# A change to a kernel

A Trainium2 kernel in raw Bass. Each change is traced through the code before it is run; then its result is given, and at the end why.

## The inputs

From the reference program:

~~~python
kernel_name = 'mk_conv_attn_hybrid_d2_conv_nchw128_r2_8d187c'
~~~

The reference program's inputs, by name, type and shape:

~~~text
x: float32 [4, 64, 32, 32]
L0_conv_gamma: float32 [64]
L0_conv_beta: float32 [64]
L0_conv_W_in: float32 [256, 64]
L0_conv_conv_w: float32 [128, 1, 4]
L0_conv_conv_b: float32 [128]
L0_conv_W_x: float32 [36, 128]
L0_conv_W_dt: float32 [128, 4]
L0_conv_b_dt: float32 [128]
L0_conv_A_log: float32 [128, 16]
L0_conv_D_skip: float32 [128]
L0_conv_W_out: float32 [64, 128]
L0_conv_W_p: float32 [64, 64]
L0_conv_b_p: float32 [64]
L0_conv_s1: float32 [1]
L0_conv_s2: float32 [1]
L1_attn_Wq: float32 [64, 64]
L1_attn_Wk: float32 [64, 64]
L1_attn_Wv: float32 [64, 64]
L1_ffn_ffn_w1: float32 [33, 19, 64, 256]
L1_ffn_ffn_b1: float32 [33, 19, 256]
L1_ffn_ffn_w2: float32 [33, 19, 256, 64]
L1_ffn_ffn_b2: float32 [33, 19, 64]
L1_ffn_wq: float32 [33, 19, 64, 64]
L1_ffn_wk: float32 [33, 19, 64, 64]
L1_ffn_wv: float32 [33, 19, 64, 64]
L1_ffn_wo: float32 [33, 19, 64, 64]
L1_ffn_attn_mask: bool [33, 19]
L1_ffn_ffn_mask: bool [33, 19]
~~~

## The kernel

This version passes the check below. Parts that the changes do not touch are left out, as marked.

~~~python
import concourse.bass as bass
from concourse import mybir
from contextlib import ExitStack
FP32 = mybir.dt.float32
BF16 = mybir.dt.bfloat16
I32 = mybir.dt.int32
U32 = mybir.dt.uint32
U8 = mybir.dt.uint8
ALU = mybir.AluOpType
ACT = mybir.ActivationFunctionType
AX = mybir.AxisListType
B, C, L = 4, 64, 1024
DI, NS, DR = 128, 16, 4
NSEQ = 2 * B
NSTEP, NOPS, HID = 33, 19, 256
XW = L + 4
HALF = 512
T2C = 2 * L
VW = 66
EPS = 1e-5
SCALE = float(C) ** -0.5
IDN, PAIR, CEN, MEAN, CAUS, SELV, IOTA, PERM = 0, 128, 256, 384, 512, 640, 672, 744
# ... lines 23 to 38 left out
        def sem(name):
            return ctx.enter_context(nc.semaphore(tag + name))
# ... lines 41 to 58 left out
        for sem, count in counts:
            eng.sem_inc(sem, count)
    def prime_pe(self, pe):
        for sem, count in ((self.q_full, 4), (self.k_full, 4), (self.v_full, 4), (self.s_full, 2 * self.GRP),
                           (self.turned, 4 * self.GRP), (self.o_full, self.GRP)):
            pe.sem_inc(sem, count)
    def prime_act(self, act):
        for sem, count in ((self.q_out, 4), (self.v_act, 2), (self.p_done, 2 * self.GRP), (self.pts_act, 2 * self.GRP), (self.rb_out, self.GRP)):
            act.sem_inc(sem, count)
    def prime_dve(self, dve):
        for sem, count in ((self.k_out, 4), (self.v_dve, 2), (self.nm_done, 2 * self.GRP), (self.pts_dve, 2 * self.GRP),
                           (self.rc_done, self.GRP), (self.o_out, self.GRP)):
# ... lines 71 to 154 left out
    def pe_turn(self, pe, k, g, r):
        nc = self.nc
        pe.wait_ge(self.p_done, 2 * (self.GRP * k + g) + r + 1)
        if g == 0 and r == 0 and not self.causal:
            pe.wait_ge(self.q_out, 4 * k + 4)
            pe.wait_ge(self.k_out, 4 * k + 4)
        for h, (a, m) in enumerate(self.halves(g)):
            if r == 0 and not (self.small(g) and self.small(g - 1)):
                atleast(pe, self.pts_act, self.evacs_done(k, g))
            if r == 0 and self.small(g - 1):
                atleast(pe, self.pts_dve, self.evacs_done(k, g))
            if r == 1 and self.small(g):
                atleast(pe, self.pts_act, self.evacs_done(k, g))
            if r == 1 and not self.small(g):
                pe.wait_ge(self.pts_dve, self.evacs_done(k, g) + len(self.halves(g)))
            o = self.turn_start(g, r)
            for j in range(a, a + m, 128):
                last = nc.tensor.transpose(self.pt[:, o + j:o + j + 128], self.p[g % 2][r][:, j:j + 128],
                                           self.w["cst"][:, IDN:IDN + 128])
            last.then_inc(self.turned, 1)
    def pe_values(self, pe, k, g, early=None):
        nc, p, bank = self.nc, g // 8, (self.ob, self.rb)[g % 2]
# ... lines 177 to 271 left out
        bank = (self.ob, self.rb)[g % 2]
# ... lines 273 to 298 left out
def build_all(nc, w, inp, scr, out):
    ctx = ExitStack()
    with ctx:
        def sb(name, shape, dt=FP32):
# ... lines 303 to 305 left out
        def sem(name):
            return ctx.enter_context(nc.semaphore(name))
        POOLED = (1, 4, 6, 8, 10, 12, 14)
        NP = len(POOLED)
        NHH, NHC, NCC, NDA, NDB, LAG = 4, 3, 4, 3, 2, 3
        LAST, UNITS, SKIP_AT, AHEAD = NSEQ - 1, NS * NSEQ, 8, 1
        u2_all = sb("u2_all", [DI, 2 * L])
        u2 = [u2_all[:, i * L:(i + 1) * L] for i in range(2)]
# ... lines 314 to 318 left out
        dtu = [dtu_all[:, i * L:(i + 1) * L] for i in range(2)]
        yg = [sb(f"yg_{i}", [DI, L]) for i in range(2)]
        bc3 = [sb(f"bc3_{i}", [128, L], BF16) for i in range(2)]
        bcf = sb("bcf", [32, L])
        da = [sb(f"da_{i}", [DI, L]) for i in range(NDA)]
        hh_all = sb("hh_all", [DI, NHH * L])
        hh = [hh_all[:, i * L:(i + 1) * L] for i in range(NHH)]
        hc = [sb(f"hc_{i}", [DI, L]) for i in range(NHC)]
        cc = [sb(f"cc_{i}", [DI, L]) for i in range(NCC)]
        bb = [sb(f"bb_{i}", [DI, L]) for i in range(2 if NP else 0)]
        dbu = [sb(f"dbu_{i}", [DI, L]) for i in range(NDB if NP else 0)]
        ex, rl = sb("ex", [DI, L]), sb("rl", [DI, L])
        pb = [ps(f"pb_{i}", [DI, L]) for i in range(2)]
        px = [ps(f"px_{h}", [128, HALF]) for h in range(2)]
        py = ps("py", [DI, L])
# ... lines 334 to 336 left out
        px_full = [sem(f"px_full{h}") for h in range(2)]
        px_free = [sem(f"px_free{h}") for h in range(2)]
        u_done, hi_done, mid_done, lo_done, bcf_done = (
            sem("u_done"), sem("hi_done"), sem("mid_done"), sem("lo_done"), sem("bcf_done"))
        g_done, d_read, e_done, one_done, lost_done, ln_done, dt_done, dtu_done = (
            sem("g_done"), sem("d_read"), sem("e_done"), sem("one_done"), sem("lost_done"),
            sem("ln_done"), sem("dt_done"), sem("dtu_done"))
        scr_in = sem("scr_in")
        c_in = [sem(f"c_in{i}") for i in range(NCC)]
        bb_in = [sem(f"bb_in{i}") for i in range(2)]
        ident, xs = w["cst"][:, IDN:IDN + 128], w["xs"]
        def half(h):
            return slice(h * HALF, (h + 1) * HALF)
# ... lines 350 to 359 left out
        X, GATE, BC, BHI, BMID, DT, ADD = range(1, 8)
        def full(s, piece):
            if s == 0:
                return {X: 1, DT: 2, ADD: 3}[piece]
# ... lines 364 to 374 stand in the diff
            return full(2 * b + 3, ADD) + 1 if b < B - 1 else full_gate(LAST) + 1
        def freed(s):
            return 1 + 2 * (s - 1) + outs_before(s - 1) if s else 0
        def freed_out(b):
            return freed(2 * b + 3) + 2 if b < B - 1 else freed(NSEQ)
        cst = w["cst"]
        nat = gate[1][:, :].rearrange("p (s c) -> p s c", c=128)
        NCA, NCB, NBC, NO, NP_, NQ, NK, NV = range(8)
        nat2 = da[1][:, 0:512].rearrange("p (s c) -> p s c", c=128)
        win, win_gates = yg[0][:, 0:2 * C].rearrange("p (j c) -> p j c", j=2), yg[0][:, C:3 * C]
        nat_x, nat_dt, conv_w, a_log = da[1][0:DR, 512:640], yg[0][:, 256:260], yg[0][:, 260:264], yg[0][:, 264:280]
        vecs, svec = yg[0][0:6, 384:512], yg[0][0:2, 512:640]
        wdtT = yg[0][0:DR, 640:768]
        wpg, wpT = yg[0][:, 768:896], yg[0][:, 896:1024]
        sval = sb("sval", [2, 1])
        mixed_done, wp_out = sem("mixed_done"), sem("wp_out")
# ... lines 391 to 402 stand in the diff
        x_in = [sem(f"x_in{p}") for p in range(2)]
        scaled, turned, turn_out, s_spread, vec_used = sem("scaled"), sem("turned"), sem("turn_out"), sem("s_spread"), sem("vec_used")
        a_exp, stats_done, aggr_done, pair_done, gn_chain = (
            sem("a_exp"), sem("stats_done"), sem("aggr_done"), sem("pair_done"), sem("gn_chain"))
        gsd_done, grs_done, z0_done, dev_done, sq_done, var_done = (
            sem("gsd_done"), sem("grs_done"), sem("z0_done"), sem("dev_done"), sem("sq_done"), sem("var_done"))
# ... lines 409 to 415 stand in the diff
        xst, vv_at = w["xst"], (B + 2) * XW
        small = gate[0]
        bufs = {"qt": u2_all, "kt": dt_all, "vv": xs[:, vv_at:vv_at + T2C].rearrange("p (g r c) -> p g r c", g=T2C // 128, r=2),
                "p": [[bb[0], bb[1]], [dbu[0], dbu[1]]], "pts": [[da[0], da[1]], [cc[0], cc[1]]],
# ... lines 420 to 436 left out
        def bank(t, h):
            return t[:, h * HALF:(h + 1) * HALF]
# ... lines 439 to 486 left out
        def run(eng, state, attend, feed, select=None):
# ... lines 488 to 521 left out
                    step()
# ... lines 523 to 528 stand in the diff
            if s == 0:
                pe.wait_ge(lo_set, h + 1)
                pe.wait_ge(hi_set, h + 1)
# ... lines 532 to 537 stand in the diff
        def pe_bc(pe, s, h):
            pe.wait_ge(u_done, 2 * s + h + 1)
# ... lines 540 to 552 stand in the diff
        def pe_bc_less_mid(pe, s, h):
            pe.wait_ge(mid_done, 2 * s + h + 1)
            nc.tensor.matmul(bc_at(s, h), w["less"][:, 1, :], bc3[s % 2][:, half(h)], start=False, stop=True,
                             skip_group_check=True).then_inc(px_full[h] if s else bc0_full[h], 1)
        def pe_dt(pe, s, h):
# ... lines 558 to 563 stand in the diff
            pe.wait_ge(ln_done, 2 * s + h + 1)
# ... lines 565 to 571 stand in the diff
                pe.wait_ge(px_free[h], freed(NSEQ))
# ... lines 573 to 575 left out
                last = nc.tensor.matmul(px[h][part(t), :], w["wg"][rows, q % 2, rows], xs[rows, at:at + HALF], start=True, stop=True)
# ... lines 577 to 587 left out
        def pe_sum(pe, u):
            if u < 0:
                return
            q, n = divmod(u, NS)
            pe.wait_ge(hc_done, u + 1)
# ... lines 593 to 603 stand in the diff
                                     start=False, stop=False, skip_group_check=True)
        def pe_out_early(pe, b):
            for h in range(2):
                pe.wait_ge(px_free[h], freed_out(b))
# ... lines 608 to 614 left out
        def pe_out_late(pe, b):
            to = part(b % 2)
            for r in range(2):
                pe.wait_ge(y_free, 2 * (2 * b + 1) + r + 1)
                for s in range(2):
                    for t in range(2):
                        last = nc.tensor.matmul(px[t][to, :], w["wo"][part(t), part(r)], yg[s][part(t), half(r)],
                                                start=False, stop=(r == 1 and s == 1), skip_group_check=True)
                        if r == 1 and s == 1:
# ... lines 624 to 640 stand in the diff
            if n == 2:
                pe.wait_ge(vec_in, 16 * 6)
            if n == 3:
                pe.wait_ge(act_w_in, 16 * 8)
            if n == WDT + 1:
                pe.wait_ge(mixed_done, 7)
            atleast(pe, turn_out, n - 1)
            if n == WDT:
                pe.wait_ge(turn_out, 4)
                nc.tensor.matmul(turn_at(n), nat_x, wdtT, start=True, stop=True).then_inc(turned, 1)
                return
            src, rows, to, _ = turns[n]
            if n == len(turns) - 1:
                pe.wait_ge(s_spread, 2)
# ... lines 655 to 680 stand in the diff
                if c < 2:
                    pe.wait_ge(g_done, 2 * LAST + c + 1)
# ... lines 683 to 693 left out
            nc.tensor.matmul(mid[c], w["wp"][:, :], w["xm2"][:, col(c)], start=True, stop=True).then_inc(map_full, 1)
# ... lines 695 to 701 left out
            nc.tensor.matmul(qk[c][0], w["wq1"][:, :], zq[:, col(c)], start=True, stop=True).then_inc(at.q_full, 1)
            nc.tensor.matmul(qk[c][1], w["wk1"][:, :], zq[:, col(c)], start=True, stop=True).then_inc(at.k_full, 1)
# ... lines 704 to 707 left out
                last = nc.tensor.matmul(v_at[m][:, j * 128:(j + 1) * 128], zq[:, g * 128:(g + 1) * 128], w["wv1"][:, :],
                                        start=True, stop=True)
# ... lines 710 to 809 left out
        def _(pe):
# ... lines 811 to 813 left out
            pe_pair(pe, 0)
            for h in range(2):
# ... lines 816 to 849 stand in the diff
                pe_b(pe, u + 1)
                pe_sum(pe, u - LAG)
                for h in range(2):
                    if q < LAST:
# ... lines 854 to 867 left out
                    if q % 2 == 0 and q > 0:
                        if n == 13 and h == 0:
                            pe_out_early(pe, q // 2 - 1)
                        if n == 14 and h == 0:
# ... lines 872 to 877 stand in the diff
            pe_first_pair(pe, NS)
# ... lines 879 to 949 left out
        def act_x(act, s, h):
            act.wait_ge(px_full[h], full(s, X))
            if s >= 2:
                act.wait_ge(hc_used, 2 * (NS * (s - 2) + SKIP_AT) + 2)
# ... lines 954 to 965 stand in the diff
        def act_lo(act, s, h):
            act.wait_ge(px_full[h], full(s, BMID))
            nc.scalar.activation(bc3[s % 2][96:128, half(h)], px[h][96:128, :], ACT.Copy).then_inc(lo_done, 1)
            act.wait_ge(lo_done, 2 * s + h + 1)
            act.sem_inc(px_free[h], 1)
        def act_dt(act, s, h):
            act.wait_ge(px_full[h], full(s, DT))
            nc.scalar.activation(ex[:, half(h)], px[h][:, :], ACT.Abs, bias=w["bdt"][:, :])
            nc.scalar.activation(rl[:, half(h)], px[h][:, :], ACT.Relu, bias=w["bdt"][:, :]).then_inc(d_read, 1)
        def act_one(act, s, h):
            act.wait_ge(d_read, 2 * s + h + 1)
            nc.scalar.activation(ex[:, half(h)], ex[:, half(h)], ACT.Exp, scale=-1.0).then_inc(e_done, 1)
            act.wait_ge(e_done, 2 * s + h + 1)
            nc.scalar.activation(px[h][:, :], ex[:, half(h)], ACT.Identity, bias=w["mone"][:, :], scale=-1.0).then_inc(one_done, 1)
# ... lines 980 to 991 stand in the diff
            atleast(act, y_free, 2 * (q - 2) + h + 1)
            nc.scalar.activation(gate[q % 2][:, half(h)], px[h][:, :], ACT.Silu).then_inc(g_done, 1)
        def act_exp(act, u):
# ... lines 995 to 1009 left out
                to = da[k % NDA]
# ... lines 1011 to 1016 stand in the diff
            act.sem_inc(px_free[h], 1)
# ... lines 1018 to 1078 left out
        def act_feed(act, k, ka, e, n, b):
            for c in range(NCH):
                for r in range(2):
                    act.wait_ge(z1_full, 4 * (NCH * k + c) + r + 1)
                    if r == 0:
                        act.wait_ge(z2_full, NCH * k + c - 1)
# ... lines 1085 to 1090 stand in the diff
            act.dma_start(nat_x, inp["W_x"][0:DR, :]).then_inc(act_w_in, 16)
            act.dma_start(nat_dt, inp["W_dt"]).then_inc(act_w_in, 16)
            act.preload_act_table_set("natural_log_exp_and_others")
# ... lines 1094 to 1099 left out
            def square(p, h):
                act.wait_ge(dev_done, 2 * p + h + 1)
# ... lines 1102 to 1108 stand in the diff
            def group(p):
                act.wait_ge(gn_chain, 3 * p + 3)
                nc.scalar.activation(gdev[:, p:p + 1], gdev[:, p:p + 1], ACT.Ln, bias=w["eps"][:, :]).then_inc(gsd_done, 1)
                act.wait_ge(gsd_done, p + 1)
                nc.scalar.activation(grs[:, p:p + 1], gdev[:, p:p + 1], ACT.Exp, scale=-0.5).then_inc(grs_done, 1)
            def raised(h):
                act.wait_ge(zn_done, h + 1)
                if h == 0:
                    act.wait_ge(turn_out, 3)
                    act.wait_ge(pad_set, 1)
                nc.scalar.activation(xs[C:128, 4 + h * HALF:4 + (h + 1) * HALF], zn[0][0:C, half(h)], ACT.Identity,
                                     bias=w["bet"][0:C, :], scale=w["gam"][0:C, :]).then_inc(hi_set, 1)
# ... lines 1121 to 1149 stand in the diff
                q, n = divmod(u, NS)
                if u == 0 or n != AHEAD + 1:
# ... lines 1152 to 1154 left out
                for h in range(2):
                    if q < LAST:
# ... lines 1157 to 1169 left out
                        if n == 11 + h:
                            act_dt_out(act, q + 1, h)
                    if n == 2:
# ... lines 1173 to 1178 stand in the diff
                act_q(act, c)
            for r in range(2):
# ... lines 1181 to 1237 left out
        def dve_lost(dve, s, h):
            dve.wait_ge(one_done, 2 * s + h + 1)
            nc.vector.scalar_tensor_tensor(ex[:, half(h)], px[h][:, :], 1.0, ex[:, half(h)],
                                           ALU.add, ALU.add).then_inc(lost_done, 1)
        def dve_dtu(dve, s, h):
# ... lines 1243 to 1254 stand in the diff
                dve.wait_ge(dtu_done, 2 * q + 2)
            if pooled(u):
                dve.wait_ge(pooled_done, pool_count(u) + 1)
                decay, drive = pb[u % 2], dbu[pool_count(u) % NDB]
            else:
                k = own_count(u)
# ... lines 1261 to 1263 left out
                decay, drive = da[k % NDA], pb[u % 2]
            dve.wait_ge(da_done, u + 1)
            atleast(dve, hc_done, u - NHH + 1)
# ... lines 1267 to 1272 stand in the diff
                    for t in range(2):
                        dve.wait_ge(px_full[t], full_out(q // 2 - 1))
                nc.vector.tensor_tensor(yg[q % 2][:, half(h)], py[:, half(h)], gate[q % 2][:, half(h)], ALU.mult).then_inc(y_free, 1)
        def dve_turned(dve, n):
# ... lines 1277 to 1286 stand in the diff
            here = slice(p, p + 1)
            dve.wait_ge(pair_done, p + 1)
            nc.vector.tensor_tensor(gdev[:, here], mv[:, p, 0:1], pg[p][:, 0:1], ALU.subtract).then_inc(gn_chain, 1)
            nc.vector.tensor_copy(gm[:, here], pg[p][:, 0:1]).then_inc(gn_chain, 1)
            dve.wait_ge(gn_chain, 3 * p + 1)
            nc.vector.scalar_tensor_tensor(gdev[:, here], gdev[:, here], gdev[:, here], pg[p][:, 1:2], ALU.mult, ALU.add).then_inc(gn_chain, 1)
        def dve_normed(dve, p, h):
            dve.wait_ge(grs_done, p + 1)
            dve.wait_ge(gn_chain, 3 * p + 3)
            at = p * L + h * HALF
            nc.vector.tensor_scalar(z0[p][:, half(h)], w["xst"][:, at:at + HALF], gm[:, p:p + 1], grs[:, p:p + 1],
# ... lines 1298 to 1303 stand in the diff
            if h == 0:
                dve.wait_ge(turn_out, 3)
                dve.wait_ge(pad_set, 1)
            nc.vector.tensor_scalar(xs[0:C, 3 + h * HALF:3 + (h + 1) * HALF], zn[0][0:C, half(h)], w["gam"][0:C, :], w["bet"][0:C, :],
                                    ALU.mult, ALU.add).then_inc(lo_set, 1)
# ... lines 1309 to 1320 stand in the diff
            nc.vector.tensor_tensor(mid[c], mid[c], sd_at(c), ALU.mult).then_inc(za_done, 1)
            dve.wait_ge(za_done, c + 1)
            nc.vector.scalar_tensor_tensor(t1[:, col(c)], mid[c], w["bp"][:, :], xst[:, col(c)], ALU.add, ALU.add).then_inc(t1_done, 1)
# ... lines 1324 to 1420 left out
        @block.vector
# ... lines 1422 to 1428 stand in the diff
            dve.wait_ge(win_in, 16 * 3)
            for slot, lo, hi in ((NCA, 3, 2), (NCB, 1, 0)):
# ... lines 1431 to 1469 stand in the diff
                    dve_y(dve, q - 1)
# ... lines 1471 to 1480 stand in the diff
                dve_k(dve, c)
# ... lines 1482 to 1578 left out
        def _(pool):
# ... lines 1580 to 1605 left out
            nc.gpsimd.tensor_scalar(svec, svec, sval[:, :], None, ALU.mult).then_inc(s_spread, 1)
            pool.wait_ge(cst_in, 16)
            nc.gpsimd.tensor_scalar(w["less"][:, 0, :], cst[:, IDN:IDN + 128], -1.0, None, ALU.mult).then_inc(sel_done, 1)
# ... lines 1609 to 1622 stand in the diff
                for i, at in ((0, IDN + C * k), (1, PERM)):
                    for r in range(2):
                        nc.gpsimd.tensor_scalar(w["skip"][rows, i, C * r:C * r + C], cst[rows, at:at + C],
# ... lines 1626 to 1633 stand in the diff
                pool_drive(pool, u + 2)
# ... lines 1635 to 1686 left out
        def sp_b(sp, u):
# ... lines 1688 to 1690 left out
            if n < 3:
                sp.wait_ge(scr_in, 16 * (q + 1))
            atleast(sp, pooled_done, k - 1)
# ... lines 1694 to 1702 stand in the diff
            for i, name in ((0, "conv_b"), (1, "b_dt"), (2, "D_skip")):
                sp.dma_start(vecs[i:i + 1, :], inp[name].rearrange("(a d) -> a d", a=1)).then_inc(vec_in, 16)
            for i, name in ((3, "gamma"), (4, "beta"), (5, "b_p")):
# ... lines 1706 to 1728 stand in the diff
                    sp_scratch(sp, q + 1)
            sp.wait_ge(y_free, 2 * LAST)
# ... lines 1731 to 1760 left out
        for name, shape in scan_only.items():
# ... lines 1762 to 1789 left out
    arrays, inp = {}, {}
# ... lines 1791 to 1802 left out
~~~

## The check

Each version is built for the chip and then run in the instruction-level simulator with its race detector on. The run must end, and the outputs must be finite and agree with the reference within bounds. A version can fail by a data race, a semaphore race, a deadlock, NaN or inf, wrong values, a read of memory that it has not written, or a refusal by the build. The simulator fills memory that was never written with NaN and refuses most reads of bytes that still belong to an earlier tile. The race detector takes semaphore waits and drains, with what follows from them, as order. Queue order serves between TensorE's matmuls and transposes, except in the row-tile case below; on another engine it does not order a compute instruction's write after an earlier compute instruction's read, whatever the distance. It also counts as data races, when nothing orders them, two engines on one PSUM bank and 32-partition quadrant, reads included; two matmuls from different row tiles of one tiling mode into one bank and quadrant; and two Pool instructions in which different Q7 cores both read or both write the same 16 partitions, the cores being counted from each operand's start partition. A wait on an engine's compute instruction covers its earlier compute instructions. Most reads of SBUF or PSUM bytes last written under another tensor's name are refused, padding included.

## Change 1, to the kernel above

~~~diff
--- before.py
+++ after.py
@@ -364,11 +364,6 @@
             return 3 + 7 * (s - 1) + outs_before(s - 1) + piece
         def bc_at(s, h):
             return px[h][:, :] if s else pb[1][:, h * HALF:(h + 1) * HALF]
-        def wait_bc(eng, s, h, piece):
-            if s:
-                eng.wait_ge(px_full[h], full(s, piece))
-            else:
-                eng.wait_ge(bc0_full[h], piece - GATE)
         def full_gate(q):
             return full(q + 1, GATE if q < LAST else X)
         def full_out(b):
@@ -391,12 +386,12 @@
         a_in, bc0_full = sem("a_in"), [sem(f"bc0_full{h}") for h in range(2)]
         stats, mv = sb("stats", [128, 2, 2, 6]), sb("mv", [128, 2, 2])
         gm, gdev, grs = sb("gm", [128, 2]), sb("gdev", [128, 2]), sb("grs", [128, 2])
-        z0, zn = [dbu[p] for p in range(2)], [hh[p] for p in range(2)]
-        sq, sd = [dt[1], u2[1]], [dtu[1], yg[1]]
-        aff = [[hc[0], hc[1]], [dt[1], dtu[1]]]
-        dev_at = [[t[:, h * HALF:(h + 1) * HALF] for h in range(2)] for t in (pb[0], py)]
-        var_at = [[px[h][:, :] for h in range(2)], [pb[0][:, h * HALF:(h + 1) * HALF] for h in range(2)]]
-        pg = [dev_at[p][0][:, 0:2] for p in range(2)]
+        z0, zn = [dbu[0], yg[1]], [hh[0], yg[1]]
+        sq, sd = [dt[1], yg[0]], [dtu[1], yg[0]]
+        aff = [[hc[0], hc[1]], [w["xm2"][:, 0:L], w["xm2"][:, L:T2C]]]
+        var_at = [px[h][:, :] for h in range(2)]
+        dev_at = [[pb[0][:, h * HALF:(h + 1) * HALF] for h in range(2)], var_at]
+        pg = [dev_at[0][p][:, 0:2] for p in range(2)]
         ones_set, pad_set, nat_set = sem("ones_set"), sem("pad_set"), sem("nat_set")
         cst_in, win_in, vec_in, act_w_in, late_in, s_in = (
             sem("cst_in"), sem("win_in"), sem("vec_in"), sem("act_w_in"), sem("late_in"), sem("s_in"))
@@ -409,7 +404,7 @@
         sd_done, rs_done, zn_done, lo_set, hi_set, aff_done = (
             sem("sd_done"), sem("rs_done"), sem("zn_done"), sem("lo_set"), sem("hi_set"), sem("aff_done"))
         xs_in = [sem(f"xs_in{s}") for s in range(NSEQ)]
-        late_turned, late_out, wpg_done, wp_full = sem("late_turned"), sem("late_out"), sem("wpg_done"), sem("wp_full")
+        late_turned, late_out, wp_full = sem("late_turned"), sem("late_out"), sem("wp_full")
         sel_done, small_done, skip_set = sem("sel_done"), sem("small_done"), sem("skip_set")
         def xs_at(s):
             return ((s % 2) * B + s // 2) * XW
@@ -523,6 +518,7 @@
             with eng.If(eng.snap(word_regs[0]) < NSTEP):
                 more()
             return n_steps
+        xd = inp["x"].rearrange("(p r) c h w -> p (r c) (h w)", r=2)
         block = ctx.enter_context(nc.Block())
         def pe_x(pe, s, h):
             atleast(pe, px_free[h], freed(s))
@@ -532,6 +528,10 @@
                 pe.wait_ge(rs_done, h + 1)
             elif h == 0:
                 pe.wait_ge(xs_in[s], 32)
+                if s == 1:
+                    pe.wait_ge(turn_out, WDT + 5)
+            if s == 2:
+                pe.wait_ge(zn_done, 2 + h + 1)
             at = xs_at(s) + h * HALF
             nc.tensor.matmul(px[h][:, :], w["wca"][:, s % 2, :], xs[:, at + 3:at + 3 + HALF], start=True, stop=False)
             nc.tensor.matmul(px[h][:, :], w["wcb"][:, s % 2, :], xs[:, at + 1:at + 1 + HALF], start=False, stop=True).then_inc(px_full[h], 1)
@@ -540,13 +540,13 @@
             if s:
                 pe.wait_ge(g_done, 2 * (s - 1) + h + 1)
             else:
-                pe.wait_ge(turn_out, len(turns))
+                pe.wait_ge(turn_out, WDT)
             nc.tensor.matmul(bc_at(s, h), w["wbc"][:, :], u2[s % 2][:, half(h)], start=True, stop=False,
                              skip_group_check=True).then_inc(px_full[h] if s else bc0_full[h], 1)
         def pe_bc_less_hi(pe, s, h):
             pe.wait_ge(hi_done, 2 * s + h + 1)
             if s == 0:
-                pe.wait_ge(sel_done, 4)
+                pe.wait_ge(sel_done, 3)
             pe.wait_ge(bcf_done, 2 * s + h + 1)
             nc.tensor.matmul(bc_at(s, h), w["less"][:, 0, :], bc3[s % 2][:, half(h)], start=False, stop=False,
                              skip_group_check=True).then_inc(px_full[h] if s else bc0_full[h], 1)
@@ -558,6 +558,8 @@
             pe.wait_ge(u_done, 2 * s + h + 1)
             if s:
                 pe.wait_ge(px_free[h], freed(s) + 1)
+            else:
+                pe.wait_ge(turn_out, WDT + 1)
             nc.tensor.matmul(px[h][:, :], w["wdt"][:, :], u2[s % 2][:, half(h)], start=True, stop=False,
                              skip_group_check=True).then_inc(px_full[h], 1)
         def pe_dt_add(pe, s, h):
@@ -565,7 +567,17 @@
             nc.tensor.matmul(px[h][:, :], ident, ex[:, half(h)], start=False, stop=False, skip_group_check=True)
             nc.tensor.matmul(px[h][:, :], ident, rl[:, half(h)], start=False, stop=True,
                              skip_group_check=True).then_inc(px_full[h], 1)
+        def pe_sum0(pe, h):
+            if h == 0:
+                pe.wait_ge(turn_out, len(turns))
+            pe.wait_ge(d_read, h + 1)
+            nc.tensor.matmul(bank(py, h), ident, rl[:, half(h)], start=True, stop=False, skip_group_check=True)
+        def pe_sum0_lost(pe, h):
+            pe.wait_ge(lost_done, h + 1)
+            nc.tensor.matmul(bank(py, h), ident, ex[:, half(h)], start=False, stop=True, skip_group_check=True).then_inc(px_full[h], 1)
         def pe_gate(pe, q, h):
+            if q == 0:
+                pe.wait_ge(late_out, 1)
             if q < LAST:
                 pe.wait_ge(u_done, 2 * (q + 1) + h + 1)
             else:
@@ -593,11 +605,15 @@
             for r in range(2):
                 if n == 0:
                     atleast(pe, y_free, 2 * (q - 1) + r + 1)
+                if u == 0:
+                    pe.wait_ge(wp_out, 3)
                 for t in range(2):
                     last = nc.tensor.matmul(py[part(t), half(r)], ident[part(r), part(r)], hc[u % NHC][part(r), half(t)],
                                             start=(n == 0), stop=(n == NS - 1), skip_group_check=True)
                 last.then_inc(hc_used, 1)
         def pe_skip(pe, q):
+            if q == 0:
+                pe.wait_ge(sel_done, 5)
             for r in range(2):
                 for t in range(2):
                     nc.tensor.matmul(py[part(t), half(r)], w["dskd"][part(r), part(r)], u2[q % 2][part(r), half(t)],
@@ -624,17 +640,17 @@
                             last.then_inc(px_full[t], 1)
         early = [(nat[:, NCA, :], 128, w["wca"][:, 0, :], 1.0), (nat[:, NCB, :], 128, w["wcb"][:, 0, :], 1.0),
                  (vecs[:, :], 6, w["vcol"][:, 0, :], 1.0), (nat_dt, 128, wdtT, 1.0), (nat[:, NBC, :], 128, w["wbc"][:, :], 1.0)]
-        later = [(win_gates, 128, w["wg"][:, 0, :], 1.0), (nat[:, NO, :], 128, w["wo"][:, :], 1.0),
-                 (svec, 2, w["scol"][:, :], 1.0)]
-        mixed = [(nat2[:, 0, :], 128, w["wca"][:, 1, :], 1.0), (nat2[:, 1, :], 128, w["wcb"][:, 1, :], 1.0),
-                 (nat2[:, 2, :], 128, w["wg"][:, 1, :], 1.0), (nat2[0:6, 3, :], 6, w["vcol"][:, 1, :], 1.0)]
-        late = [(nat[:, NP_, :], wpT), (nat[:, NQ, :], w["wq1"][:, :]), (nat[:, NK, :], w["wk1"][:, :]), (nat[:, NV, :], w["wv1"][:, :])]
+        mixed = [(nat2[0:6, 3, :], 6, w["vcol"][:, 1, :], 1.0),
+                 (nat2[:, 0, :], 128, w["wca"][:, 1, :], 1.0), (nat2[:, 1, :], 128, w["wcb"][:, 1, :], 1.0),
+                 (nat2[:, 2, :], 128, w["wg"][:, 1, :], 1.0)]
+        later = [(svec, 2, w["scol"][:, :], 1.0)]
+        late = [(win_gates, w["wg"][:, 0, :]), (nat[:, NO, :], w["wo"][:, :]), (nat[:, NP_, :], wpT), (nat[:, NQ, :], w["wq1"][:, :]), (nat[:, NK, :], w["wk1"][:, :]), (nat[:, NV, :], w["wv1"][:, :])]
         WDT = len(early)
         turns = early + [None] + mixed + later
         def turn_at(n, shape=(128, 128)):
-            return pb[1][0:shape[0], (n % 2) * HALF:(n % 2) * HALF + shape[1]]
+            return py[0:shape[0], (n % 2) * HALF:(n % 2) * HALF + shape[1]]
         def late_at(n):
-            return pb[0][:, (n % 2) * HALF:(n % 2) * HALF + 128]
+            return py[:, (n % 2) * HALF:(n % 2) * HALF + 128]
         def pe_turn(pe, n):
             if n == 0:
                 pe.wait_ge(scaled, 4)
@@ -655,26 +671,31 @@
             nc.tensor.transpose(turn_at(n, to.shape), src, cst[0:rows, IDN:IDN + rows]).then_inc(turned, 1)
         def pe_pair(pe, p):
             pe.wait_ge(aggr_done, p + 1)
+            if p == 1:
+                pe.wait_ge(zn_done, 2)
             nc.tensor.matmul(pg[p], cst[:, PAIR:PAIR + 128], mv[:, p, :], start=True, stop=True).then_inc(pair_done, 1)
         def pe_dev(pe, p, h):
             pe.wait_ge(z0_done, 2 * p + h + 1)
+            if p == 1:
+                pe.wait_ge(px_free[h], freed(2))
             nc.tensor.matmul(dev_at[p][h], cst[:, CEN:CEN + 128], z0[p][:, half(h)], start=True, stop=True).then_inc(dev_done, 1)
         def pe_var(pe, p, h):
             pe.wait_ge(sq_done, 2 * p + h + 1)
-            if p == 1:
-                pe.wait_ge(wp_out, 2)
-            nc.tensor.matmul(var_at[p][h], cst[:, MEAN:MEAN + 128], sq[p][:, half(h)], start=True, stop=True).then_inc(var_done, 1)
+            nc.tensor.matmul(var_at[h], cst[:, MEAN:MEAN + 128], sq[p][:, half(h)], start=True, stop=True).then_inc(var_done, 1)
+        def pe_again(pe, h):
+            pe.wait_ge(sd_done, 2 + h + 1)
+            nc.tensor.matmul(dev_at[1][h], cst[:, CEN:CEN + 128], z0[1][:, half(h)], start=True, stop=True).then_inc(dev_done, 1)
         def pe_late(pe):
             pe.wait_ge(late_in, 16 * 8)
-            pe.wait_ge(zn_done, 2)
+            pe.wait_ge(dt_done, 2)
             for n, (src, to) in enumerate(late):
                 atleast(pe, late_out, n - 1)
                 nc.tensor.transpose(late_at(n), src, cst[:, IDN:IDN + 128]).then_inc(late_turned, 1)
         def pe_wp(pe):
-            pe.wait_ge(wpg_done, 1)
+            pe.wait_ge(wp_out, 1)
             pe.wait_ge(late_out, len(late))
             nc.tensor.matmul(late_at(0), cst[:, CEN:CEN + 128], wpg, start=True, stop=True)
-            nc.tensor.matmul(pb[0][:, 128:129], wpT, w["bet"][:, :], start=True, stop=True).then_inc(wp_full, 1)
+            nc.tensor.matmul(py[:, 128:129], wpT, w["bet"][:, :], start=True, stop=True).then_inc(wp_full, 1)
         def pe_mid_dev(pe, call, c):
             if call == IN:
                 pe.wait_ge(xm_done, 2 * B * (c // 2 + 1) // 2)
@@ -816,34 +837,28 @@
                 pe_dev(pe, 0, h)
             for n in range(2):
                 pe_turn(pe, n)
-            pe_pair(pe, 1)
             for h in range(2):
                 pe_var(pe, 0, h)
             for n in range(2, WDT + 1):
                 pe_turn(pe, n)
-            for h in range(2):
-                pe_dev(pe, 1, h)
-            for n in range(WDT + 1, WDT + 5):
+            pe_x(pe, 0, 0)
+            for n in range(WDT + 1, WDT + 3):
+                pe_turn(pe, n)
+            pe_x(pe, 0, 1)
+            for n in range(WDT + 3, len(turns)):
                 pe_turn(pe, n)
             for h in range(2):
-                pe_x(pe, 0, h)
-            for n in range(WDT + 5, len(turns)):
-                pe_turn(pe, n)
+                pe_bc(pe, 0, h)
+                pe_dt(pe, 0, h)
+            pe_pair(pe, 1)
             for h in range(2):
-                pe_dt(pe, 0, h)
-            for h in range(2):
-                pe_bc(pe, 0, h)
-            pe_late(pe)
-            pe_wp(pe)
-            for h in range(2):
-                pe_var(pe, 1, h)
-            for h in range(2):
+                pe_sum0(pe, h)
                 pe_bc_less_hi(pe, 0, h)
-            for h in range(2):
-                pe_dt_add(pe, 0, h)
+            pe_sum0_lost(pe, 0)
             for h in range(2):
                 pe_bc_less_mid(pe, 0, h)
-            pe.wait_ge(sel_done, 5)
+            pe_sum0_lost(pe, 1)
+            pe.wait_ge(sel_done, 4)
             pe_b(pe, 0)
             for u in range(UNITS):
                 q, n = divmod(u, NS)
@@ -872,6 +887,17 @@
                             pe_out_late(pe, q // 2 - 1)
                     if n == 5 and h == 0:
                         pe_skip(pe, q)
+                if u == 0:
+                    pe_late(pe)
+                    pe_wp(pe)
+                if q == 0:
+                    for h in range(2):
+                        if n == 13:
+                            pe_dev(pe, 1, h)
+                        if n == 14:
+                            pe_var(pe, 1, h)
+                        if n == 15:
+                            pe_again(pe, h)
                 if q == LAST:
                     pe_first_pair(pe, n)
             pe_qk(pe, 0)
@@ -954,12 +980,11 @@
                 act.wait_ge(dtu_done, 2 * (s - 2) + h + 1)
             nc.scalar.activation(u2[s % 2][:, half(h)], px[h][:, :], ACT.Silu, bias=w["cb"][:, :]).then_inc(u_done, 1)
         def act_hi(act, s, h):
-            wait_bc(act, s, h, BC)
+            act.wait_ge(px_full[h], full(s, BC))
             atleast(act, b_full, own_count(NS * (s - 1)))
-            nc.scalar.activation(bc3[s % 2][:, half(h)], bc_at(s, h), ACT.Copy).then_inc(hi_done, 1)
-            if s:
-                act.wait_ge(scr_in, 16 * s)
-                nc.scalar.activation(bcf[:, half(h)], px[h][0:32, :], ACT.Copy).then_inc(bcf_done, 1)
+            nc.scalar.activation(bc3[s % 2][:, half(h)], px[h][:, :], ACT.Copy).then_inc(hi_done, 1)
+            act.wait_ge(scr_in, 16 * s)
+            nc.scalar.activation(bcf[:, half(h)], px[h][0:32, :], ACT.Copy).then_inc(bcf_done, 1)
         def act_mid(act, s, h):
             act.wait_ge(px_full[h], full(s, BHI))
             nc.scalar.activation(bc3[s % 2][64:128, half(h)], px[h][64:128, :], ACT.Copy).then_inc(mid_done, 1)
@@ -980,12 +1005,26 @@
         def act_ln(act, s, h):
             act.wait_ge(lost_done, 2 * s + h + 1)
             nc.scalar.activation(px[h][:, :], px[h][:, :], ACT.Ln, scale=-1.0).then_inc(ln_done, 1)
+        def act_ln0(act, h):
+            act.wait_ge(one_done, h + 1)
+            nc.scalar.activation(dt[0][:, half(h)], px[h][:, :], ACT.Ln, scale=-1.0).then_inc(ln_done, 1)
+        def act_late(act, n):
+            act.wait_ge(late_turned, n + 1)
+            nc.scalar.activation(late[n][1], late_at(n), ACT.Copy).then_inc(late_out, 1)
+            if late[n][1] is wpT:
+                act.wait_ge(late_out, n + 1)
+                nc.scalar.activation(wpg, wpT, ACT.Identity, scale=w["gam"][:, :]).then_inc(wp_out, 1)
+        def act_wp(act):
+            act.wait_ge(wp_full, 1)
+            nc.scalar.activation(w["wp"][:, :], late_at(0), ACT.Copy).then_inc(wp_out, 1)
+            nc.scalar.activation(w["bp"][:, :], py[:, 128:129], ACT.Identity, bias=w["vcol"][:, 0, 5:6]).then_inc(wp_out, 1)
+        def act_affine(act, kind):
+            act.wait_ge(zn_done, 4)
+            nc.scalar.activation(aff[1][kind], zn[1][:, :], ACT.Identity, bias=w["vcol"][:, kind, 4:5],
+                                 scale=w["vcol"][:, kind, 3:4]).then_inc(aff_done, 1)
         def act_dt_out(act, s, h):
             act.wait_ge(px_full[h], full(s, ADD))
             atleast(act, scan_done, NS * (s - 1))
-            if s == 1:
-                for v in (4, 6):
-                    act.wait_ge(xs_in[v], 32)
             nc.scalar.activation(dt[s % 2][:, half(h)], px[h][:, :], ACT.Copy).then_inc(dt_done, 1)
         def act_gate(act, q, h):
             act.wait_ge(px_full[h], full_gate(q))
@@ -1011,6 +1050,9 @@
             nc.scalar.activation(to[:, :], dt[q % 2][:, :], ACT.Exp, scale=w["aneg"][:, n:n + 1]).then_inc(da_done, 1)
         def act_out(act, b, h):
             act.wait_ge(px_full[h], full_out(b))
+            if b == 0:
+                for s in range(4, NSEQ):
+                    act.wait_ge(xs_in[s], 32)
             r, at = C * (b % 2), (b // 2) * L + h * HALF
             nc.scalar.activation(w["xm2"][r:r + C, at:at + HALF], px[h][r:r + C, :], ACT.Copy).then_inc(xm_done, 1)
             act.wait_ge(xm_done, 2 * b + h + 1)
@@ -1085,6 +1127,7 @@
                     nc.scalar.activation(zh[c % 2][r][0], bank(pb[r], 0), ACT.Relu, bias=b1[:, 0:1]).then_inc(zh_act, 1)
         @block.scalar
         def _(act):
+            act.dma_start(w["xst"][:, HALF:L], xd[0, :, HALF:L]).then_inc(x_in[0], 16)
             act.dma_start(cst[:, :], inp["consts"]).then_inc(cst_in, 16)
             for row in (0, 64, 96, 32):
                 act.dma_start(nat[row:row + 32, NBC, :], inp["W_x"][DR:DR + 32, :]).then_inc(act_w_in, 16)
@@ -1102,7 +1145,7 @@
                 nc.scalar.activation(sq[p][:, half(h)], dev_at[p][h], ACT.Square).then_inc(sq_done, 1)
             def log(p, h):
                 act.wait_ge(var_done, 2 * p + h + 1)
-                nc.scalar.activation(sd[p][:, half(h)], var_at[p][h], ACT.Ln, bias=w["eps"][:, :]).then_inc(sd_done, 1)
+                nc.scalar.activation(sd[p][:, half(h)], var_at[h], ACT.Ln, bias=w["eps"][:, :]).then_inc(sd_done, 1)
             def inverse(p, h):
                 act.wait_ge(sd_done, 2 * p + h + 1)
                 nc.scalar.activation(sd[p][:, half(h)], sd[p][:, half(h)], ACT.Exp, scale=-0.5).then_inc(rs_done, 1)
@@ -1121,29 +1164,22 @@
             group(0)
             for h in range(2):
                 square(0, h)
-            group(1)
+            act.wait_ge(a_in, 16)
+            nc.scalar.activation(w["aneg"][:, :], a_log, ACT.Exp).then_inc(a_exp, 1)
             for h in range(2):
                 log(0, h)
                 inverse(0, h)
-            for h in range(2):
-                raised(h)
-            for h in range(2):
-                square(1, h)
-            act.wait_ge(a_in, 16)
-            nc.scalar.activation(w["aneg"][:, :], a_log, ACT.Exp).then_inc(a_exp, 1)
+            raised(0)
+            act.preload_act_table_set("silu_and_others")
+            raised(1)
             for h in range(2):
                 act_x(act, 0, h)
-            act.preload_act_table_set("exp_and_others")
-            for piece in (act_dt, act_one, act_hi, act_ln):
-                for h in range(2):
-                    piece(act, 0, h)
+            act.preload_act_table_set("natural_log_exp_and_others")
             for h in range(2):
-                log(1, h)
-            act.preload_act_table_set("exp_and_others")
-            for h in range(2):
-                inverse(1, h)
-            for h in range(2):
-                act_dt_out(act, 0, h)
+                act_dt(act, 0, h)
+                act_one(act, 0, h)
+                act_ln0(act, h)
+            act.wait_ge(dt_done, 2)
             act.wait_ge(small_done, 1)
             act_exp(act, 0)
             for u in range(UNITS):
@@ -1173,6 +1209,24 @@
                         act_gate(act, q, h)
                     if q % 2 == 0 and q > 0 and n == 15:
                         act_out(act, q // 2 - 1, h)
+                if n == 2 and q < LAST:
+                    act.preload_act_table_set("natural_log_exp_and_others")
+                if u == 0:
+                    group(1)
+                    for i in range(len(late)):
+                        act_late(act, i)
+                    act_wp(act)
+                if u == 14:
+                    for h in range(2):
+                        square(1, h)
+                if u == 15:
+                    for h in range(2):
+                        log(1, h)
+                    for h in range(2):
+                        inverse(1, h)
+                if u == NS + 3:
+                    for kind in range(2):
+                        act_affine(act, kind)
                 if q == LAST:
                     act_first_pair(act, n)
             for c in range(2):
@@ -1243,12 +1297,13 @@
             dve.wait_ge(dt_done, 2 * s + h + 1)
             if s >= 2:
                 dve.wait_ge(pooled_done, NP * (s - 1))
-            if s == 1:
-                for v in (5, 7):
-                    dve.wait_ge(xs_in[v], 32)
-            nc.vector.tensor_tensor(dtu[s % 2][:, half(h)], px[h][:, :], u2[s % 2][:, half(h)], ALU.mult).then_inc(dtu_done, 1)
+            nc.vector.tensor_tensor(dtu[s % 2][:, half(h)], px[h][:, :] if s else dt[0][:, half(h)], u2[s % 2][:, half(h)], ALU.mult).then_inc(dtu_done, 1)
             dve.wait_ge(dtu_done, 2 * s + h + 1)
             dve.sem_inc(px_free[h], 1)
+        def dve_dt0(dve, h):
+            dve.wait_ge(px_full[h], full(0, ADD))
+            dve.wait_ge(ln_done, h + 1)
+            nc.vector.tensor_tensor(dt[0][:, half(h)], bank(py, h), dt[0][:, half(h)], ALU.add).then_inc(dt_done, 1)
         def dve_unit(dve, u):
             q, n = divmod(u, NS)
             if n == 0:
@@ -1267,6 +1322,8 @@
             nc.vector.tensor_tensor_scan(hh[u % NHH][:, :], decay[:, :], drive[:, :], 0.0,
                                          ALU.mult, ALU.add).then_inc(scan_done, 1)
         def dve_y(dve, q):
+            if q == 1:
+                dve.wait_ge(aff_done, 4)
             for h in range(2):
                 dve.wait_ge(hc_used, 2 * NS * (q + 1) - 1 + h)
                 if q >= 2 and h == 0:
@@ -1277,10 +1334,11 @@
             to, by = (w["wdt"][:, :], 1.0) if n == WDT else turns[n][2:]
             dve.wait_ge(turned, n + 1)
             nc.vector.tensor_scalar(to, turn_at(n, to.shape), by, None, ALU.mult).then_inc(turn_out, 1)
-        def dve_stats(dve, p):
-            dve.wait_ge(x_in[p], 16)
-            for h in range(2):
-                nc.vector.bn_stats(stats[:, p, h, :], w["xst"][:, p * L + h * HALF:p * L + (h + 1) * HALF]).then_inc(stats_done, 1)
+        def dve_stats(dve, p, h):
+            if h == 0 or p == 0:
+                dve.wait_ge(x_in[p], 16 if p else 32)
+            nc.vector.bn_stats(stats[:, p, h, :], w["xst"][:, p * L + h * HALF:p * L + (h + 1) * HALF]).then_inc(stats_done, 1)
+        def dve_aggr(dve, p):
             dve.wait_ge(stats_done, 2 * p + 2)
             nc.vector.bn_aggr(mv[:, p, :], stats[:, p, :, :].rearrange("p h s -> p (h s)")).then_inc(aggr_done, 1)
         def dve_group(dve, p):
@@ -1298,6 +1356,8 @@
                                     ALU.subtract, ALU.mult).then_inc(z0_done, 1)
         def dve_zn(dve, p, h):
             dve.wait_ge(rs_done, 2 * p + h + 1)
+            if p == 1:
+                dve.wait_ge(dev_done, 4 + h + 1)
             nc.vector.tensor_tensor(zn[p][:, half(h)], dev_at[p][h], sd[p][:, half(h)], ALU.mult).then_inc(zn_done, 1)
         def dve_lowered(dve, h):
             dve.wait_ge(zn_done, h + 1)
@@ -1309,12 +1369,6 @@
         def dve_copied(dve, to, src, ready, done):
             dve.wait_ge(*ready)
             nc.vector.tensor_copy(to, src).then_inc(done, 1)
-        def dve_late(dve, n):
-            dve.wait_ge(late_turned, n + 1)
-            nc.vector.tensor_copy(late[n][1], late_at(n)).then_inc(late_out, 1)
-            if n == 0:
-                dve.wait_ge(late_out, 1)
-                nc.vector.tensor_scalar(wpg, wpT, w["gam"][:, :], None, ALU.mult).then_inc(wpg_done, 1)
         def dve_t1(dve, c):
             dve.wait_ge(ln_rs, nth(IN, c) + 1)
             dve.wait_ge(map_full, c + 1)
@@ -1422,7 +1476,9 @@
         def _(dve):
             ea.prime_dve(dve)
             ea.prime(dve, (h_ffn, NCH), (zh_dve, 2 * NCH))
-            dve_stats(dve, 0)
+            for h in range(2):
+                dve_stats(dve, 0, h)
+            dve_aggr(dve, 0)
             dve_group(dve, 0)
             for h in range(2):
                 dve_normed(dve, 0, h)
@@ -1431,39 +1487,36 @@
                 for part, tap in ((0, lo), (1, hi)):
                     nc.vector.tensor_scalar(nat[:, slot, C * part:C * part + C], win[:, 0, :],
                                             conv_w[:, tap:tap + 1], None, ALU.mult).then_inc(scaled, 1)
-            dve_stats(dve, 1)
             for n in range(2):
                 dve_turned(dve, n)
-            dve_group(dve, 1)
-            for n in range(2, WDT + 1):
+            dve_stats(dve, 1, 0)
+            for n in range(2, 4):
                 dve_turned(dve, n)
-            for h in range(2):
-                dve_normed(dve, 1, h)
             for h in range(2):
                 dve_zn(dve, 0, h)
                 dve_lowered(dve, h)
-            for n in range(WDT + 1, WDT + 5):
+            for n in range(4, WDT + 3):
                 dve_turned(dve, n)
-            for n in range(WDT + 5, len(turns)):
+            dve_stats(dve, 1, 1)
+            dve_aggr(dve, 1)
+            for n in range(WDT + 3, len(turns)):
                 dve_turned(dve, n)
-            for n in range(len(late)):
-                dve_late(dve, n)
-            dve.wait_ge(wp_full, 1)
-            nc.vector.tensor_copy(w["wp"][:, :], late_at(0)).then_inc(wp_out, 1)
-            nc.vector.tensor_tensor(w["bp"][:, :], w["vcol"][:, 0, 5:6], pb[0][:, 128:129], ALU.add).then_inc(wp_out, 1)
             dve.wait_ge(a_exp, 1)
             nc.vector.tensor_scalar(w["aneg"][:, :], w["aneg"][:, :], -1.0, None, ALU.mult).then_inc(small_done, 1)
             for h in range(2):
-                dve_lost(dve, 0, h)
-            for h in range(2):
-                dve_copied(dve, bcf[:, half(h)], bc_at(0, h)[0:32, :], (hi_done, h + 1), bcf_done)
-            for h in range(2):
-                dve_copied(dve, bc3[0][64:128, half(h)], bc_at(0, h)[64:128, :], (bc0_full[h], 2), mid_done)
-            for h in range(2):
-                dve_zn(dve, 1, h)
-                dve_copied(dve, bc3[0][96:128, half(h)], bc_at(0, h)[96:128, :], (bc0_full[h], 3), lo_done)
-            for h in range(2):
-                dve_dtu(dve, 0, h)
+                dve_copied(dve, bc3[0][:, half(h)], bc_at(0, h), (bc0_full[h], 1), hi_done)
+                dve_copied(dve, bcf[:, half(h)], bc_at(0, h)[0:32, :], (bc0_full[h], 1), bcf_done)
+            dve_group(dve, 1)
+            dve_copied(dve, bc3[0][64:128, half(0)], bc_at(0, 0)[64:128, :], (bc0_full[0], 2), mid_done)
+            dve_lost(dve, 0, 0)
+            dve_copied(dve, bc3[0][64:128, half(1)], bc_at(0, 1)[64:128, :], (bc0_full[1], 2), mid_done)
+            dve_copied(dve, bc3[0][96:128, half(0)], bc_at(0, 0)[96:128, :], (bc0_full[0], 3), lo_done)
+            dve_dt0(dve, 0)
+            dve_dtu(dve, 0, 0)
+            dve_lost(dve, 0, 1)
+            dve_copied(dve, bc3[0][96:128, half(1)], bc_at(0, 1)[96:128, :], (bc0_full[1], 3), lo_done)
+            dve_dt0(dve, 1)
+            dve_dtu(dve, 0, 1)
             for u in range(UNITS):
                 q, n = divmod(u, NS)
                 if n == LAG and q > 0:
@@ -1471,10 +1524,14 @@
                 dve_unit(dve, u)
                 for h in range(2):
                     if q < LAST:
+                        if u == 4:
+                            dve_normed(dve, 1, h)
                         if n == 9 + h:
                             dve_lost(dve, q + 1, h)
                         if n == 11 + h:
                             dve_dtu(dve, q + 1, h)
+                    if u == NS - 1:
+                        dve_zn(dve, 1, h)
                 if q == LAST:
                     dve_first_pair(dve, n)
             for c in range(2):
@@ -1609,14 +1666,11 @@
             nc.gpsimd.tensor_scalar(w["less"][:, 1, 0:96], cst[:, IDN:IDN + 96], 0.0, None, ALU.mult).then_inc(sel_done, 1)
             nc.gpsimd.tensor_scalar(w["less"][:, 1, 96:128], cst[:, IDN + 96:IDN + 128], -1.0, None, ALU.mult).then_inc(sel_done, 1)
             nc.gpsimd.tensor_copy(w["sel"][:, :, :], cst[:, SELV:SELV + NS].unsqueeze(2).broadcast_to((128, NS, 128))).then_inc(sel_done, 1)
-            def affine(p, kind):
-                if kind and p == 0:
-                    pool.wait_ge(turn_out, WDT + 5)
-                pool.wait_ge(zn_done, 2 * p + 2)
-                nc.gpsimd.tensor_scalar(aff[p][kind][:, :], zn[p][:, :], w["vcol"][:, kind, 3:4], w["vcol"][:, kind, 4:5],
+            for kind in range(2):
+                pool.wait_ge(zn_done, 2)
+                pool.wait_ge(turn_out, WDT + 2 if kind else 3)
+                nc.gpsimd.tensor_scalar(aff[0][kind][:, :], zn[0][:, :], w["vcol"][:, kind, 3:4], w["vcol"][:, kind, 4:5],
                                         ALU.mult, ALU.add).then_inc(aff_done, 1)
-            affine(0, 1)
-            affine(0, 0)
             pool.wait_ge(turn_out, len(turns))
             for k in range(2):
                 rows = slice(C * k, C * k + C)
@@ -1626,8 +1680,6 @@
                                                 w["scol"][rows, i:i + 1], None, ALU.mult).then_inc(skip_set, 1)
                 pool.wait_ge(skip_set, 4 * k + 4)
             nc.gpsimd.tensor_scalar(w["dskd"][:, :], cst[:, IDN:IDN + 128], w["dsk"][:, :], None, ALU.mult).then_inc(sel_done, 1)
-            affine(1, 0)
-            affine(1, 1)
             for u in range(2):
                 pool_drive(pool, u)
             for u in range(UNITS):
@@ -1694,9 +1746,7 @@
             sp.dma_start(bb[k % 2][:, :], scr[q % 2, n:n + 1, :].broadcast_to((128, L))).then_inc(bb_in[k % 2], 16)
         @block.sync
         def _(sp):
-            xd = inp["x"].rearrange("(p r) c h w -> p (r c) (h w)", r=2)
-            for p in range(2):
-                sp.dma_start(w["xst"][:, p * L:(p + 1) * L], xd[p, :, :]).then_inc(x_in[p], 16)
+            sp.dma_start(w["xst"][:, 0:HALF], xd[0, :, 0:HALF]).then_inc(x_in[0], 16)
             sp.dma_start(win, inp["W_in"].rearrange("(j d) c -> d j c", j=2)).then_inc(win_in, 16)
             sp.dma_start(yg[0][:, 2 * C:3 * C], inp["W_in"][DI:2 * DI, :]).then_inc(win_in, 16)
             sp.dma_start(conv_w, inp["conv_w"].rearrange("d a k -> d (a k)")).then_inc(win_in, 16)
@@ -1706,23 +1756,23 @@
                 sp.dma_start(vecs[i:i + 1, :].rearrange("a (r c) -> a r c", r=2),
                              inp[name].rearrange("(a r c) -> a r c", a=1, r=1).broadcast_to((1, 2, C))).then_inc(vec_in, 16)
             sp.dma_start(a_log, inp["A_log"]).then_inc(a_in, 16)
+            sp.dma_start(w["xst"][:, L:T2C], xd[1, :, :]).then_inc(x_in[1], 16)
             def spread(s):
                 b, kind = s // 2, s % 2
                 p, rows = b // 2, slice(C * (b % 2), C * (b % 2) + C)
-                sp.wait_ge(aff_done, 2 * p + (1 if kind != p else 2))
+                sp.wait_ge(aff_done, 2 * p + kind + 1)
                 sp.wait_ge(pad_set, 1)
                 sp.dma_start(xs[0:C, xs_at(s) + 3:xs_at(s) + 3 + L], aff[p][kind][rows, :]).then_inc(xs_in[s], 16)
                 sp.dma_start(xs[C:128, xs_at(s) + 4:xs_at(s) + 4 + L], aff[p][kind][rows, :]).then_inc(xs_in[s], 16)
-            for s in (1, 3, 2):
+            for s in (2, 1, 3):
                 spread(s)
             sp_scratch(sp, 0)
             for u in range(3):
                 sp_b(sp, u)
             for u in range(UNITS):
                 q, n = divmod(u, NS)
-                if u == 4:
-                    for s in range(4, NSEQ):
-                        spread(s)
+                if NS + 8 <= u < NS + 12:
+                    spread(u - NS - 4)
                 sp_c(sp, u)
                 sp_b(sp, u + 3)
                 if n == 8 and q < LAST:
~~~

### Trace

1. The hunks, in the diff's order.
- `wait_bc` goes.
- `z0/zn/sq/sd/aff/dev_at/var_at/pg` move: pair 1 now uses `yg[1]`, `yg[0]`, `xm2` and banks `px[h]`, and `pg` the two banks of `pb[0]`.
- `wpg_done` goes; `xd` is hoisted.
- `pe_x`, `pe_bc`, `pe_bc_less_hi` and `pe_dt` get new waits on `turn_out`, `zn_done` and `sel_done`.
- `pe_sum0`/`pe_sum0_lost` accumulate in `py`; `pe_gate`, `pe_sum` and `pe_skip` get waits.
- The turn lists are reordered, and turns and late turns move to `py`.
- `pe_pair`, `pe_dev`, `pe_var`, `pe_again`, `pe_late` and `pe_wp` change; the PE prologue and loop are reordered.
- ACT: `act_hi` loses s=0. `act_ln0`, `act_late`, `act_wp` and `act_affine` are new, `act_out` gets `xs_in` waits, half of `xst` is loaded here, and the prologue is rewritten.
- DVE: `dve_dt0` is new; stats are split; prologue and loop are reordered.
- Pool keeps only `aff[0]`. SP spreads 2, 1, 3 early and 4 to 7 at u = 24 to 27.

2. Counts on `px_full[h]` for s = 0. `full(0, ...)` asks X 1, DT 2, ADD 3. The increments are `pe_x` (1), `pe_dt` (2) and `pe_sum0_lost` (3), while `pe_bc` and the two `less` matmuls go to `bc0_full[h]` (1, 2, 3). They agree.

3. Can the prologue lock? PE issues sum0(0), less_hi(0), sum0(1), less_hi(1), sum0_lost(0), less_mid(0), less_mid(1), sum0_lost(1).
- DVE makes hi and bcf for both halves, then group(1), mid(0), lost(0), mid(1), lo(0), dt0(0), dtu(0), lost(1), lo(1), dt0(1), dtu(1).
- sum0_lost(0) needs `lost_done` 1, and DVE reaches it once `bc0_full[0]` is 2, which less_hi(0) gave earlier.
- less_mid(1) needs `mid_done` 2, before any wait of DVE on `px_full[0]` 3; sum0_lost(0) has given that 3 by then.
- sum0_lost(1) needs `lost_done` 2, reached after dtu(0).
- group(1) needs `pair_done` 2, issued before sum0(0). There is no cycle.

4. Bank `px[h]` in the softplus of s = 0. ACT runs, for each h, `act_dt`, `act_one`, `act_ln0`. `act_one` writes `px[h]` and increments `one_done`. Two readers follow:
- ACT: `act.wait_ge(one_done, h + 1)`, then Ln of `px[h][:, :]` into `dt[0]`, incrementing `ln_done`.
- DVE: `dve.wait_ge(one_done, 2 * s + h + 1)`, then `scalar_tensor_tensor(ex[:, half(h)], px[h][:, :], 1.0, ...)`, incrementing `lost_done`.

`px[h]` is [128, 512] fp32, one whole bank on all four quadrants. The old `act_ln` waited for `lost_done`; `act_ln0` does not. Does anything else order the two?

5. From ln0(0) to lost(0,0): DVE's earlier waits are `bc0_full[0]` 1 and 2, `bc0_full[1]` 1, `pair_done` 2 and the turns.
- `bc0_full[0]` 2 comes from less_hi(0), after sum0(0), which waits `d_read` 1. That is `act_dt(0, 0)`, before ln0(0) on ACT.
- The first wait that covers ln0(0) is `d_read` 2 in sum0(1), which PE issues after less_hi(0) and which does not feed the `bc0_full[0]` 2 increment.
- `pair_done` 2 comes from `pe_pair(pe, 1)`, after `pe_dt(0, h)` but before any wait on `d_read`.
- `ln_done` is first awaited in `dve_dt0(0)`, after lost(0,0).

So lost(0,0) may run before, with or after ln0(0).

6. From lost(0,0) to ln0(0): between `act_one(0, 0)` and `act_ln0(0)`, ACT has only the `one_done` wait. `lost_done` is awaited by `pe_sum0_lost` on PE. Nothing leads back to ACT before its Ln, so neither direction holds.

7. For h = 1: before lost(0,1) DVE has awaited `ln_done` 1 in dt0(0) and `px_full[0]` 3, through which PE has waited `d_read` 2. That increment is by act_dt(0,1), ahead of ln0(1). `ln_done` 2 is awaited only in dt0(1), after lost(0,1). The pair is equally open.

8. Is a read against a read harmless? Data is not altered by either, since ln0 writes `dt[0]` and lost writes `ex`. The Trainium skill's PSUM page nevertheless says that ScalarE and VectorE reading one bank and quadrant together raise `PSUM_COLLISION`, reads against reads included. The check counts the same pair as a data race.

9. Turns on `py`. `dve_turned` evacuates, sum0(0) waits `turn_out` at `len(turns)`, and `pe_late` waits `dt_done` 2, after DVE's reads of `py` in dt0. `pe_sum(0)` waits `wp_out` 3, after ACT's reads of `py`. These close.

10. Group-norm pair 1.
- `pe_dev(1, h)` at u = 13 waits `px_free[h]` at `freed(2)`, the last release of s = 1. The square, var, log, `pe_again` and zn steps alternate by `sq_done` 3/4, `var_done` 3/4, `sd_done` 3/4 and `dev_done` 5/6.
- zn overwrites `z0[1]` (both `yg[1]`) only after `dev_done` 4 + h + 1, which covers `pe_again`'s read.
- `pe_x(2, h)` waits `zn_done` 3 + h before it writes `px[h]`.
- `yg[0]` is reused by square(1): the late transposes and the `wpg` matmul are covered by `wp_full` in `act_wp`.

Closed.

11. `aff_done` has two incrementers. Pool gives 1 and 2, ACT 3 and 4 after `zn_done` 4. PE waited `xs_in[1]` 32, whose spread waits `aff_done` 2, ahead of the `pe_dev(1, h)` work that leads to `zn_done` 4. The order holds; spread(4..7) ask 3 or 4. `act_out(0)` waits `xs_in` 4 to 7 before it reuses `xm2`, and `dve_y(1)` waits `aff_done` 4 before it writes `yg[1]`.

12. Weighing. The unordered pair in steps 4 to 7 is present on every run because no wait path exists in either direction, and it is met in the prologue, before the loop. Nothing earlier was found: no lock, count mismatch or illegal operand. The forecast is a PSUM bank conflict between `act_ln0` and `dve_lost` on `px[0]`, reported as a data race.

Verdict before the run: it fails with a data race (chance of passing: 5 in 100).

### Result

The version failed with a data race.

~~~text
PsumBankConflict: PSUM bank conflict (core 0): DVE READ(px_0) and the earlier Activation READ(px_0) both use PSUM bank 4, partitions 0-31, and nothing orders them: the earlier instruction is Activation instruction #28 and engine DVE is only synchronized with Activation instructions through #27.
Prior Instruction I-4948 : ACT Activation wait:S[one_done]>=1 out=[dt.float32@dt_all_set:[[2048, 128], [1, 512]]] in=[dt.float32@px_0_set:[[512, 128], [1, 512]], 0, -1, 0] func=ActivationFunctionType.Ln  update:S[ln_done]++1
Current Instruction I-7510 : DVE TensorScalarPtr wait:S[one_done]>=1 out=[dt.float32@ex_set:[[1024, 128], [1, 512]]] in=[dt.float32@px_0_set:[[512, 128], [1, 512]], 1, dt.float32@ex_set:[[1024, 128], [1, 512]]] op0=AluOpType.add reverse0=False op1=AluOpType.add reverse1=False apply_transpose=False is_tensor_scalar_addr=False is_scalar_tensor_tensor=True is_tensor_tensor_scan=False negate_second_output=False  update:S[lost_done]++1
~~~

## Trying a fix

Steps 4 to 7 found it: the ACT Ln behind `ln_done` and the DVE op behind `lost_done` both wait only `one_done`, here at 1, and read `px_0`, bank 4. `act_ln0` must wait `lost_done`, which covers both halves; a wait inside shared `dve_lost` would lock against `act_ln`.

~~~diff
--- before.py
+++ after.py
@@ -1007,5 +1007,5 @@
             nc.scalar.activation(px[h][:, :], px[h][:, :], ACT.Ln, scale=-1.0).then_inc(ln_done, 1)
         def act_ln0(act, h):
-            act.wait_ge(one_done, h + 1)
+            act.wait_ge(lost_done, h + 1)
             nc.scalar.activation(dt[0][:, half(h)], px[h][:, :], ACT.Ln, scale=-1.0).then_inc(ln_done, 1)
         def act_late(act, n):
~~~

Each Ln now follows DVE's read, and `lost_done` also implies `one_done`. The new edge closes no cycle: `dve_lost` for half 0 needs only `bc0_full[0]` 2 and `d_read` 1 behind it, and for half 1 it needs `ln_done` 1 and `d_read` 2, which ACT gives before its second Ln. No count or space changes. The remaining risk is a later fault in this large change, in the loop or behind lines left out, that the early stop hid. Chance of passing: 76 in 100.

The patched version failed with a data race.

~~~text
RaceCondition: Single-core race (core 0)
WRITE(hh_all) without proper synchronization with prior op READ(hh_all) which is Pool instruction #34, but this WRITE is only synchronized with Pool instructions through #32.
Prior Instruction I-10510 :  PL TensorScalarPtr wait:S[turn_out]>=7 out=[dt.float32@hc_1_set:[[1024, 128], [1, 1024]]] in=[dt.float32@hh_all_set:[[4096, 128], [1, 1024]], dt.float32@w_vcol_set+9:[[12, 128], [1, 1]], dt.float32@w_vcol_set+10:[[12, 128], [1, 1]]] op0=AluOpType.mult reverse0=False op1=AluOpType.add reverse1=False apply_transpose=False is_tensor_scalar_addr=False is_scalar_tensor_tensor=False is_tensor_tensor_scan=False negate_second_output=False  update:S[aff_done]++1
[cut]
~~~

### A second try, on top of the first

The bank conflict is gone, and a fault that it hid shows. The READ is Pool's `tensor_scalar` into `hc_1`, the affine of kind 1, which takes `zn[0]`, that is `hh[0]` in `hh_all`. The message is cut before it names the writer; by the code it is likely the scan of unit 0, since `hh[u % NHH]` is `hh[0]`. Synchronization reaches Pool #32, likely the `sel` copy, with #33 and #34 the two affines. The old code had `pe.wait_ge(sel_done, 5)` before `pe_b(pe, 0)`, and that fifth increment came after the affines. The change asks only 4 there and moved 5 to `pe_skip`. DVE must learn that both reads are over: `aff_done` 2 before its loop supplies that, leaves PE's shortened wait alone, and covers kind 0 too.

~~~diff
--- before.py
+++ after.py
@@ -1518,4 +1518,5 @@
             dve_dt0(dve, 1)
             dve_dtu(dve, 0, 1)
+            dve.wait_ge(aff_done, 2)
             for u in range(UNITS):
                 q, n = divmod(u, NS)
~~~

The wait stands before the first scan, so every write of `hh_all` by DVE's loop follows both Pool reads. Pool reaches the second affine after `zn_done` 2 and `turn_out` 7, both given earlier by DVE, so no cycle forms. ACT's increments 3 and 4 of `aff_done` need `zn_done` 4, which DVE gives after this wait, so the count stays sound. Another reuse that leaned on `sel_done` 5, or one in the loop, may still be open. Chance of passing: 70 in 100.

The patched version passed the check.

The run confirms that the two added orders suffice for the check; the patched version was not run on a chip. Both are real cures: the Ln follows DVE's read, and the first scan follows both affines. Given up is the overlap of each pair. The first try is wrong that `dve_lost` for half 0 needs "only" two counts. It also stands behind `one_done` 1, `bc0_full[1]` 1 and `pair_done` 2 among others, none of which needs ACT's first Ln, so there is still no cycle. The second try guessed at left-out lines for the places of the `sel` copy and the affines in Pool's count. The cut message does not name the writer either. That it is unit 0's scan is inferred from `hh[u % NHH]`, and the pass with a wait just before DVE's loop agrees with it.

## Why change 1 failed

The deciding rule is the check's: two engines on one PSUM bank and quadrant need an order, reads included. The passing kernel's `act_ln` had `act.wait_ge(lost_done, 2 * s + h + 1)`, as its Ln overwrote `px`. Writing to `dt[0]` seemed to remove that need, but the bank is still shared. The h = 1 pair was open in the same way.

The second fault falls under another rule: a write to SBUF must be ordered after another engine's earlier read. Before the change PE waited for the fifth `sel_done` ahead of `pe_b(pe, 0)`, and the first scan takes its drive from `pb[0]`. The body of `pe_b` and DVE's wait for it are left out. If that call writes `pb[0]` and the scan waits for it, as the names suggest, the wait protected `hh[0]` without naming it.

The skill's PSUM page says that ScalarE and VectorE reads of one bank and quadrant at once raise `PSUM_COLLISION` and mostly return wrong data, so on a chip the run is spoiled whenever the two overlap.

The trace in hindsight. Steps 4 to 7 decided the first failure: they found the missing `lost_done` wait and showed that neither direction is ordered. The message settles the h = 0 pair; no run tested h = 1 alone, and the patched version orders both.

Two false details stand in step 1. The first is "half of `xst` is loaded here": ACT loads `HALF:L`, 512 of the 2048 columns, a quarter. The second is "new waits" for `pe_bc` and `pe_bc_less_hi`: their existing waits are lowered, `turn_out` from `len(turns)` to `WDT` and `sel_done` from 4 to 3.

Step 5's list of DVE's earlier waits is not complete: `grs_done` 1, `rs_done` 1 and 2, and `a_exp` 1 are also ACT's. ACT gives all of them before `act_x`, so none covers its Ln and the step's conclusion holds.

The trace missed the second fault, which the first try's run showed. Step 1 lists the moved `zn`, but no step asks who still reads `hh[0]` when `dve_unit(0)` writes it. The lowered `pe.wait_ge(sel_done, 4)` before `pe_b(pe, 0)` deserved that question, since Pool's affines stand between the fourth increment and the fifth.

Step 11 leans on the left-out call of `pe_x` for s = 1.

To carry over. When an in-place PSUM step is redirected to SBUF and its wait is relaxed, check whether another engine still reads or writes that bank and quadrant: two reads need an order too. When a wait count is lowered, list the earlier instructions that the higher count used to cover.
